# Gated delta-rule attention layer with short convolutions and mixture of experts

A Trainium2 kernel in raw Bass, and a series of changes to it. Each change is traced through the code, then its result is given.

Each turn runs, where `attention` is set, the attention of one sequence of 256 tokens and, where `experts` is set, the expert half of another. TensorE fills eight PSUM banks in the order that `fill_order` lists. `await_fill` waits until `bank_filled` has counted a given fill, and `claim` holds TensorE until the bank's previous contents have been read. ScalarE does the exponentials, `Silu`, copies and the newest tap of the convolutions, VectorE does their other taps and the linked small arithmetic, and GpSimd builds the masks `gm` and `bm` in two alternating halves. Named semaphores such as `gm_ready`, `sq_ready` and `qk_ready` order the engines, and each counts one increment per finished piece.

## The inputs

The reference program's inputs, by name, type and shape:

~~~text
L0_attn_x: float32 [16, 256, 128]
L0_attn_w_q: float32 [128, 1024]
L0_attn_w_k: float32 [128, 1024]
L0_attn_w_v: float32 [128, 2048]
L0_attn_w_a: float32 [128, 16]
L0_attn_w_b: float32 [128, 16]
L0_attn_w_g: float32 [128, 2048]
L0_attn_w_out: float32 [2048, 128]
L0_attn_A_log: float32 [16]
L0_attn_dt_bias: float32 [16]
L0_attn_conv_q: float32 [1024, 4]
L0_attn_conv_k: float32 [1024, 4]
L0_attn_conv_v: float32 [2048, 4]
L0_attn_norm_w: float32 [128]
L0_ffn_gate_w: float32 [8, 128]
L0_ffn_wg: float32 [8, 128, 176]
L0_ffn_wu: float32 [8, 128, 176]
L0_ffn_wd: float32 [8, 176, 128]
L0_ffn_swg: float32 [128, 352]
L0_ffn_swu: float32 [128, 352]
L0_ffn_swd: float32 [352, 128]
~~~

## The kernel

This version passes the check below. Parts that the changes do not touch are left out, as marked.

~~~python
from contextlib import ExitStack
import concourse.bass as bass
from concourse import mybir
F32 = mybir.dt.float32
I32 = mybir.dt.int32
ALU = mybir.AluOpType
ACT = mybir.ActivationFunctionType
AX_X = mybir.AxisListType.X
P = 128
HEADS = 16
DK = 64
DV = 128
TAPS = 4
TILES = 2
TOK = TILES * P
PAD = TAPS - 1
BLOCKS = 2 * HEADS * DK // P
QBLOCKS = BLOCKS // 2
GROUPS = 8
SUPERS = 4
HALF = P // 2
SUB = 16
SUBS = P // SUB
LEVELS = (16, 32)
EXPERTS = 8
INTER = 176
UNIT = 2 * INTER
CHUNKS = EXPERTS // 2 + 1
HID = CHUNKS * UNIT
RSQRT_MAGIC = float(0x5F3759DF)
LN_EPS = 1e-5
L2_EPS = 1e-6
RMS_EPS = 1e-5
Q_SCALE = DK ** -0.5
C_ID, C_LE, C_GT, C_YM = 0, 128, 256, 384
C_IND = C_YM + 64 * len(LEVELS)
C_SUB = C_IND + 4 * HEADS - 2
C_END = C_SUB + SUB * SUB
def build_layer(nc, x, w_q, w_k, w_v, w_a, w_b, w_g, w_out, A_log, dt_bias, conv_q, conv_k, conv_v,
                norm_w, gate_w, wg, wu, wd, swg, swu, swd, consts, out):
    batches = x.shape[0]
    with ExitStack() as ctx:
        def sb(name, shape, dt=F32):
            return ctx.enter_context(nc.sbuf_tensor(name, shape, dt))
        def sem(name):
            return ctx.enter_context(nc.semaphore(name))
# ... lines 47 to 99 left out
        flat_state = state[:, :, :].rearrange("p j d -> p (j d)")
        flat_ktok = ktok[:, :, :].rearrange("p h d -> p (h d)")
        def sub_tile(t, i):
            return t[:, 512 * i:512 * (i + 1)].rearrange("p (q a b) -> p q a b", q=2, a=SUB)
        sub_n, sub_w = sub_tile(flat_state, 0), sub_tile(flat_state, 1)
        sub_t, sub_prod = sub_tile(flat_ktok, 0), flat_ktok[:, 512:1024]
        shape = (GROUPS * 4, SUBS, SUB, SUB)
        sub_in = nc.dram_tensor("sub_in", shape, F32, kind="Internal").ap()
        sub_out_w = nc.dram_tensor("sub_out_w", shape, F32, kind="Internal").ap()
        sub_out_t = nc.dram_tensor("sub_out_t", shape, F32, kind="Internal").ap()
        def by_partition(d):
            return d.rearrange("g b s t -> g (b s t)").rearrange("g (b n) -> (g b) n", b=4)\
                .rearrange("p (q s t) -> p q s t", q=2, s=SUB)
        def heads_of(g):
            q, par = (g % 4) // 2, g % 2
            return [8 * q + par + 2 * k for k in range(4)]
        def by_group(t, g):
            c, q, par = g // 4, (g % 4) // 2, g % 2
            v = t[:, c]
            v = v[:, 8 * q:8 * q + 8]
            if len(v.shape) == 3:
                return v.rearrange("p (k two) d -> p two k d", two=2)[:, par]
            return v.rearrange("p (k two) -> p two k", two=2)[:, par]
        def over_cols(v, n):
            return v.unsqueeze(2).broadcast_to([P, v.shape[1], n])
        def over_heads(v, n):
            return v.unsqueeze(1).broadcast_to([P, n, v.shape[1]])
        banks = [ctx.enter_context(nc.psum_tensor(f"bank{i}", [P, 512], F32)) for i in range(8)]
        units = [(k, c) for k in range(CHUNKS) for c in range(TILES)]
        EARLY_DECAYS = 5
        def merges(experts):
            pairs = []
            for n in LEVELS:
                pairs += [[("Y", n, s), ("Y", n, s + 1)] for s in range(0, SUPERS, 2)]
                pairs += [[("TY", n, s), ("WY", n, s)] for s in range(SUPERS)]
            after = [("vt", 0), ("vt", 4), ("v", 4), ("vt", 1), ("v", 5), ("vt", 5), ("v", 6), None, ("v", 7), ("vt", 2),
                     ("vt", 6), None]
            order = [("v", i) for i in range(4)] + [("gate", i) for i in range(4)]
            if experts:
                order += [("up", 0)]
            for u, (pair, extra) in enumerate(zip(pairs, after), 1):
                order += [pair[0]]
                if experts and u <= len(units):
                    order += [("weigh", u - 1)]
                order += [pair[1]]
                if experts:
                    order += expert_steps(u)
                if extra:
                    order += [extra]
                if experts and u == len(units) + 1:
                    order += [("outputs",)]
            order += [("Y64", 0), ("gate", 4), ("Y64", 1), ("Y64", 2), ("gate", 5), ("Y64", 3), ("vt", 3), ("vt", 7)]
            order += [("W64", 0), ("gate", 6), ("W64", 1), ("ktok", 0), ("W64", 2), ("gate", 7), ("W64", 3), ("ktok", 1)]
            return order
        def expert_steps(u):
            out_ = []
            if u < len(units):
                out_ += [("up", u)]
            if 1 <= u <= len(units):
                out_ += [("flip", u - 1)]
            if 2 <= u < len(units) + 2:
                out_ += [("down", u - 2)]
            return out_
        def all_expert_steps():
            out_ = []
            for u in range(len(units) + 2):
                if 1 <= u <= len(units):
                    out_ += [("weigh", u - 1)]
                out_ += expert_steps(u)
            return out_
        vt_order = [i for what, i, *_ in merges(False) if what == "vt"]
        def banks_of(steps):
            out_ = []
            for what, *at in steps:
                if what == "up":
                    out_ += [("up1", *at), ("up2", *at)]
                elif what == "flip":
                    out_ += [("zT", *at)]
                elif what not in ("down", "weigh"):
                    out_ += [(what, *at)]
            return out_
        def fill_order(attention, experts):
            if not attention:
                return [("hT", 0), ("route", 0)] + [("down_", c) for c in range(TILES)] + banks_of(all_expert_steps())
            order = [("xT", 0), ("ab", 0)]
            order += [("qk", i) for i in range(BLOCKS // 2)]
            if experts:
                order += [("hT", 0), ("route", 0)]
            order += [("gam", 0), ("norms", 0)] + [("decay", g) for g in range(EARLY_DECAYS)]
            order += [("normsT", 0)] + [("decay", g) for g in range(EARLY_DECAYS, GROUPS)]
            order += [("kk", g) for g in range(GROUPS)]
            if experts:
                order += [("down_", c) for c in range(TILES)]
            order += banks_of(merges(experts))
            order += [("y", g) for g in range(4)] + [("state", q) for q in range(2)]
            order += [("ks", g) for g in range(4, 8)]
            order += [("qk_", g) for g in range(4)] + [("o", g) for g in range(4)]
            order += [("qk_", g) for g in range(4, 8)]
            order += [("y", g) for g in range(4, 8)]
            order += [(k, g) for g in range(4, 8) for k in ("o", "qs")]
            order += [("oT", g) for g in range(4)] + [("attn", 0)]
            order += [("oT", g) for g in range(4, 8)] + [("attn", 1)]
# ... lines 202 to 223 left out
        def bank(*key):
            return banks[fill_at[key][0]]
        def full(*key):
            return bank_filled[fill_at[key][0]]
        def await_fill(eng, *key):
            b, t = fill_at[key]
            eng.wait_ge(bank_filled[b], t + 1)
# ... lines 231 to 305 left out
        def level(n):
            return LEVELS.index(n)
# ... lines 308 to 322 left out
        def claim(pe, *key):
            if key in before:
                what, *at = before[key]
                pe.wait_ge(*read_by[what](*at))
        def sm(i, n=32):
            return small[:, i, 0:TILES * n].rearrange("p (c n) -> p c n", c=TILES)
# ... lines 329 to 339 left out
        with nc.Block() as block:
# ... lines 341 to 364 left out
            @block.scalar
            def _(act):
                raw = [
                    (w_o[:, :, :], w_out.rearrange("(h d) n -> d h n", d=DV)),
# ... lines 369 to 371 left out
                for dst, src in raw:
                    act.dma_start(dst, src).then_inc(raw_in, 16)
                act.wait_ge(raw_in, 16 * len(raw))
                nc.scalar.activation(decay_row[:, :], decay_row[:, :], ACT.Exp).then_inc(prep_done, 1)
            @block.vector
            def _(dve):
                nc.vector.memset(wexp[:, :, EXPERTS:EXPERTS + 2], 1.0)
                for e in range(EXPERTS):
                    nc.vector.memset(rank_row[:, e:e + 1], float(EXPERTS - e))
                dve.wait_ge(raw_in, 16 * 3)
                nc.vector.tensor_scalar(w_o[:, :, :], w_o[:, :, :], norm_col[:, 0:1], None, ALU.mult)
                dve.wait_ge(prep_done, 1)
                nc.vector.tensor_scalar(decay_row[:, :], decay_row[:, :], -1.0, None, ALU.mult)
        def turn_of(b_in, b_out):
# ... lines 386 to 392 left out
            def tiles_of_seq(t, b):
                at = slice(b, b + 1) if isinstance(b, int) else bass.ds(b, 1)
                return t[at, :, :].rearrange("o (c p) d -> p (o c) d", p=P)
            with nc.Block() as block:
                @block.sync
                def _(sp):
                    if attention:
                        sp.dma_start(xin[:, :, :], tiles_of_seq(x, b_in)).then_inc(x_loaded, 16)
                        sp.wait_ge(nt_ready, GROUPS)
                        n_rows = nt[:, :, :, :].rearrange("p g k t -> p (g k) t")
                        for k in range(SUBS):
# ... lines 404 to 424 left out
                def _(pe):
                    T = nc.tensor
                    def mm(o, l, r, start=True, stop=True):
                        return T.matmul(o, l, r, start=start, stop=stop)
                    def experts_input():
                        claim(pe, "hT", 0)
                        pe.wait_ge(x2_normed, 1)
                        for c in range(TILES):
                            last = T.transpose(bank("hT", 0)[:, c * P:(c + 1) * P], xn2[:, c, :], ident)
                        last.then_inc(full("hT", 0), 1)
                        claim(pe, "route", 0)
                        pe.wait_ge(hT_ready, 1)
                        for c in range(TILES):
                            last = mm(bank("route", 0)[:, EXPERTS * c:EXPERTS * (c + 1)], hT[:, c * P:(c + 1) * P], w_route[:, :])
                        last.then_inc(full("route", 0), 1)
                    def up(u):
                        k, c = units[u]
                        for what, w in (("up1", w_up1), ("up2", w_up2)):
                            claim(pe, what, u)
                            mm(bank(what, u)[:, 0:UNIT], hT[:, c * P:(c + 1) * P],
                               w[:, UNIT * k:UNIT * (k + 1)]).then_inc(full(what, u), 1)
                    def flip(u):
                        k, c = units[u]
                        claim(pe, "zT", u)
                        pe.wait_ge(z_ready, u + 1)
                        for j in range(3):
                            w = min(P, UNIT - j * P)
                            last = T.transpose(bank("zT", u)[0:w, j * P:(j + 1) * P], zf[u % 2][:, j * P:j * P + w], ident)
                        last.then_inc(full("zT", u), 1)
# ... lines 454 to 465 left out
                    if not attention:
                        experts_input()
                        for c in range(TILES):
                            claim(pe, "down_", c)
# ... lines 470 to 482 left out
                    last.then_inc(full("ab", 0), 1)
                    def project(what, i, w):
                        claim(pe, what, i)
                        for j in range(2):
                            last = mm(bank(what, i)[:, TOK * j:TOK * (j + 1)], w[:, (2 * i + j) * P:(2 * i + j + 1) * P], xT[:, :])
                        last.then_inc(full(what, i), 1)
                    for i in range(BLOCKS // 2):
                        project("qk", i, w_qk)
                    def decays(g):
                        claim(pe, "decay", g)
                        pe.wait_ge(gm_ready, g + 1)
                        mm(bank("decay", g)[:, :], gt_mask, gm[g % 2].rearrange("p h t -> p (h t)")).then_inc(full("decay", g), 1)
                    if experts:
                        experts_input()
                    claim(pe, "gam", 0)
                    pe.wait_ge(g_ready, 1)
                    mm(bank("gam", 0)[:, 0:HEADS], le_mask, g_tok[:, 1, :]).then_inc(full("gam", 0), 1)
                    claim(pe, "norms", 0)
                    for j in range(BLOCKS):
                        pe.wait_ge(sq_ready, j // 2 + 1)
                        at = C_IND + 2 * HEADS - 2 - 2 * j
                        last = mm(bank("norms", 0)[0:2 * HEADS, 0:TOK], con[:, at:at + 2 * HEADS], sq[:, j, :],
                                  start=(j == 0), stop=(j == BLOCKS - 1))
                        if j % 2 and BLOCKS // 2 - EARLY_DECAYS <= j // 2 + 1 < BLOCKS // 2:
                            decays(j // 2 + 1 - (BLOCKS // 2 - EARLY_DECAYS))
                    last.then_inc(full("norms", 0), 1)
                    claim(pe, "normsT", 0)
                    pe.wait_ge(norm_copied, 1)
                    for c in range(TILES):
                        last = T.transpose(bank("normsT", 0)[:, 32 * c:32 * (c + 1)], norm_rows[:, c * P:(c + 1) * P],
                                           con[0:2 * HEADS, C_ID:C_ID + 2 * HEADS])
                    last.then_inc(full("normsT", 0), 1)
                    for g in range(EARLY_DECAYS, GROUPS):
                        decays(g)
                    def head_T(h, c, block0):
                        po = DK * (h % 2)
                        return qkT[po:po + DK, block0 + h // 2, c * P:(c + 1) * P]
                    for g in range(GROUPS):
                        claim(pe, "kk", g)
                        pe.wait_ge(qk_ready, BLOCKS // 2)
                        for k, h in enumerate(heads_of(g)):
                            kT = head_T(h, g // 4, QBLOCKS)
                            last = mm(bank("kk", g)[:, k * P:(k + 1) * P], kT, kT)
                        last.then_inc(full("kk", g), 1)
                    if experts:
                        for c in range(TILES):
                            claim(pe, "down_", c)
                    def fill_v(i):
                        project("v", i, w_val)
                    def fill_gate(i):
                        c, n = i // 4, i % 4
                        claim(pe, "gate", i)
                        mm(bank("gate", i)[:, :], xT[:, c * P:(c + 1) * P],
                           w_gate[:, 512 * n:512 * (n + 1)]).then_inc(full("gate", i), 1)
                    def fill_qk(g):
                        claim(pe, "qk_", g)
                        for k, h in enumerate(heads_of(g)):
                            last = mm(bank("qk_", g)[:, k * P:(k + 1) * P], head_T(h, g // 4, QBLOCKS), head_T(h, g // 4, 0))
                        last.then_inc(full("qk_", g), 1)
                    def fill_ktok(q):
                        claim(pe, "ktok", q)
                        for j in range(4):
                            last = T.transpose(bank("ktok", q)[:, j * P:(j + 1) * P], qkT[:, QBLOCKS + 4 * q + j, 0:P], ident)
                        last.then_inc(full("ktok", q), 1)
                    def fill_vt(i):
                        c, n = i // 4, i % 4
                        claim(pe, "vt", i)
                        pe.wait_ge(vT_ready, 2 * n + 2)
                        for k in range(4):
                            last = T.transpose(bank("vt", i)[:, k * P:(k + 1) * P], vT[:, 4 * n + k, c * P:(c + 1) * P], ident)
                        last.then_inc(full("vt", i), 1)
                    def fill_Y(n, s):
                        claim(pe, "Y", n, s)
                        if level(n) == 0:
                            pe.wait_ge(inv_loaded, 16 * 2 * SUBS)
                        else:
                            pe.wait_ge(t_ready, SUPERS * (level(n) - 1) + s + 1)
                        for i in range(8):
                            for lo in (0, HALF):
# ... lines 562 to 565 left out
                    def fill_TY(n, s):
                        claim(pe, "TY", n, s)
                        pe.wait_ge(y_masked, SUPERS * level(n) + s + 1)
                        if level(n):
                            pe.wait_ge(w_ready, SUPERS * (level(n) - 1) + s + 1)
                        for i in range(8):
                            for lo in (0, HALF):
# ... lines 573 to 575 left out
                    def fill_WY(n, s):
                        claim(pe, "WY", n, s)
                        for i in range(8):
                            for lo in (0, HALF):
                                r = slice(lo, lo + HALF)
                                last = mm(bank("WY", n, s)[r, HALF * i:HALF * (i + 1)], ymid[r, s, i, :], winv[r, s, i, :])
                        last.then_inc(full("WY", n, s), 1)
                    hi, lo_ = slice(HALF, P), slice(0, HALF)
                    done = SUPERS * (len(LEVELS) - 1)
                    def fill_Y64(s):
                        claim(pe, "Y64", s)
                        pe.wait_ge(t_ready, done + s + 1)
                        for i in range(8):
                            last = mm(bank("Y64", s)[hi, HALF * i:HALF * (i + 1)], nt[lo_, 2 * s + i // 4, i % 4, hi], tinv[lo_, s, i, :])
                        last.then_inc(full("Y64", s), 1)
                    def fill_W64(s):
                        claim(pe, "W64", s)
                        pe.wait_ge(y64_ready, s + 1)
                        pe.wait_ge(w_ready, done + s + 1)
                        for i in range(8):
                            last = mm(bank("W64", s)[lo_, HALF * i:HALF * (i + 1)], ymid[hi, s, i, :], nt[hi, 2 * s + i // 4, i % 4, hi])
                        last.then_inc(full("W64", s), 1)
                    fill.update({"v": fill_v, "vt": fill_vt, "Y": fill_Y, "TY": fill_TY, "WY": fill_WY, "Y64": fill_Y64,
                                 "W64": fill_W64, "ktok": fill_ktok, "gate": fill_gate})
# ... lines 600 to 613 left out
                    def attend(g):
                        claim(pe, "o", g)
                        pe.wait_ge(p_ready, g + 1)
                        pe.wait_ge(y_ready, g + 1)
                        for k, h in enumerate(heads_of(g)):
                            last = mm(bank("o", g)[:, k * P:(k + 1) * P], eb[:, g, k, :], ysol[:, g // 4, h, :])
                        last.then_inc(full("o", g), 1)
                    def read_state(what, g, block0):
                        claim(pe, what, g)
                        pe.wait_ge(state_ready, (g - 4) // 2 + 1)
                        for k, h in enumerate(heads_of(g)):
                            po = DK * (h % 2)
                            last = mm(bank(what, g)[:, k * P:(k + 1) * P], head_T(h, 1, block0), state[po:po + DK, h // 2, :])
                        last.then_inc(full(what, g), 1)
# ... lines 628 to 665 left out
                def _(act):
                    A = nc.scalar
                    def copy_hT():
                        await_fill(act, "hT", 0)
                        A.activation(hT, bank("hT", 0)[:, 0:TOK], ACT.Copy).then_inc(hT_ready, 1)
                    def route_exp():
                        act.wait_ge(route_args, 1)
                        A.activation(rt[1], rt[0], ACT.Exp).then_inc(route_exps, 1)
                    def silu_up(u):
                        await_fill(act, "up1", u)
                        if u >= 2:
                            await_fill(act, "zT", u - 2)
                        A.activation(zf[u % 2], bank("up1", u)[:, 0:UNIT], ACT.Silu).then_inc(sg_ready, 1)
                    def copy_zT(u):
                        await_fill(act, "zT", u)
                        if u >= 2:
                            act.wait_ge(zT_used, u - 1)
                        A.activation(zT[u % 2][:, 0:2 * P], bank("zT", u)[:, 0:2 * P], ACT.Copy)
                        w = UNIT - 2 * P
                        A.activation(zT[u % 2][0:w, 2 * P:3 * P], bank("zT", u)[0:w, 2 * P:3 * P],
                                     ACT.Copy).then_inc(zT_ready, 1)
                    if not attention:
                        copy_hT()
                        route_exp()
                        for what, *at in all_expert_steps():
# ... lines 691 to 694 left out
                        return
                    await_fill(act, "xT", 0)
                    A.activation(xT[:, :], bank("xT", 0)[:, 0:TOK], ACT.Copy).then_inc(xT_ready, 1)
                    act.wait_ge(ab_args, 1)
                    A.activation(ab_exp, ab_arg, ACT.Exp, scale=-1.0).then_inc(ab_exps, 1)
                    def newest_tap(what, i, dst, first_block, done):
                        await_fill(act, what, i)
                        for j in range(2):
                            last = A.activation(dst[:, 2 * i + j, :], bank(what, i)[:, TOK * j:TOK * (j + 1)], ACT.Copy,
                                                scale=taps[:, first_block + 2 * i + j, TAPS - 1:TAPS])
                        last.then_inc(done, 1)
                    for i in range(BLOCKS // 2):
                        newest_tap("qk", i, qkT, 0, tap3_done)
                    if experts:
                        copy_hT()
                    for i in range(GROUPS):
                        act.wait_ge(conv_done, i + 1)
                        v = qkT[:, 2 * i:2 * i + 2, :]
                        A.activation(v, v, ACT.Silu).then_inc(qk_ready, 1)
                        act.wait_ge(qk_ready, i + 1)
                        A.activation(sq[:, 2 * i:2 * i + 2, :], v, ACT.Square).then_inc(sq_ready, 1)
                    def decay_exp(g):
                        await_fill(act, "decay", g)
                        A.activation(eb[:, g, :, :].rearrange("p k t -> p (k t)"), bank("decay", g)[:, :],
                                     ACT.Exp).then_inc(decay_ready, 1)
                    await_fill(act, "norms", 0)
                    A.activation(norm_rows[:, :], bank("norms", 0)[0:2 * HEADS, 0:TOK], ACT.Copy).then_inc(norm_copied, 1)
                    await_fill(act, "gam", 0)
                    A.activation(gamma, bank("gam", 0)[:, 0:HEADS], ACT.Exp).then_inc(gamma_ready, 1)
                    for g in range(GROUPS):
                        decay_exp(g)
                    if experts:
                        route_exp()
                    def silu_v(i):
                        act.wait_ge(v_conv_done, i + 1)
                        v = vT[:, 2 * i:2 * i + 2, :]
                        A.activation(v, v, ACT.Silu).then_inc(vT_ready, 1)
                    silus = 0
                    for what, *at in merges(experts):
                        if what == "v":
                            i, = at
                            newest_tap("v", i, vT, BLOCKS, v_tap3)
                            if i >= 4:
                                silu_v(silus)
                                silus += 1
                        elif what == "gate":
                            i, = at
                            c, n = i // 4, i % 4
                            await_fill(act, "gate", i)
                            A.activation(sgate[:, c, 4 * n:4 * n + 4, :].rearrange("p h d -> p (h d)"), bank("gate", i)[:, :],
                                         ACT.Silu).then_inc(sgate_ready, 1)
                        elif what == "up":
                            silu_up(*at)
                        elif what == "flip":
                            copy_zT(*at)
                        elif what == "vt":
                            c, n = at[0] // 4, at[0] % 4
                            while silus < 2 * n + 2:
                                silu_v(silus)
                                silus += 1
                            await_fill(act, "vt", *at)
                            A.activation(vr[:, c, 4 * n:4 * n + 4, :].rearrange("p h d -> p (h d)"), bank("vt", *at)[:, :],
                                         ACT.Copy).then_inc(v_ready, 1)
                        elif what == "Y64":
                            s, = at
                            await_fill(act, "Y64", s)
                            A.activation(ymid[HALF:P, s, :, :].rearrange("p i t -> p (i t)"), bank("Y64", s)[HALF:P, :],
                                         ACT.Copy).then_inc(y64_ready, 1)
                        elif what == "W64":
                            s, = at
                            await_fill(act, "W64", s)
                            A.activation(nt[0:HALF, 2 * s:2 * s + 2, :, HALF:P].rearrange("p a k t -> p (a k) t"),
                                         bank("W64", s)[0:HALF, :].rearrange("p (i t) -> p i t", i=8),
                                         ACT.Copy).then_inc(full_ready, 1)
                    def copy_y(g):
                        await_fill(act, "y", g)
                        A.activation(by_group(ysol, g), bank("y", g)[:, :].rearrange("p (k d) -> p k d", k=4),
                                     ACT.Copy).then_inc(y_ready, 1)
                    def copy_o(g):
                        await_fill(act, "o", g)
                        A.activation(by_group(vr, g), bank("o", g)[:, :].rearrange("p (k d) -> p k d", k=4),
                                     ACT.Copy).then_inc(o_copied, 1)
                    def squares(g):
                        scratch = (winv if g < 4 else tinv)[:, g % 4].rearrange("p i t -> p (i t)")
                        for k, h in enumerate(heads_of(g)):
                            last = A.activation(scratch[:, k * DV:(k + 1) * DV], vr[:, g // 4, h, :], ACT.Square,
                                                accum_out=o_ssq[:, g // 4, h:h + 1])
                        last.then_inc(o_squares, 1)
                    for g in range(4):
                        copy_y(g)
                    for q in range(2):
                        await_fill(act, "state", q)
                        A.activation(state[:, 4 * q:4 * q + 4, :].rearrange("p j d -> p (j d)"), bank("state", q)[:, :],
                                     ACT.Copy).then_inc(state_ready, 1)
                    for g in range(4):
                        copy_o(g)
                    for g in range(4):
                        act.wait_ge(o_copied, g + 1)
                        squares(g)
                    for g in range(4, 8):
# ... lines 795 to 797 left out
                    def copy_oT(g):
                        await_fill(act, "oT", g)
                        A.activation(oT[:, g, :, :].rearrange("p k t -> p (k t)"), bank("oT", g)[:, :],
                                     ACT.Copy).then_inc(oT_ready, 1)
                    for g in range(4, 8):
                        act.wait_ge(o_ready, g - 3)
                        squares(g)
                    for g in range(GROUPS):
                        copy_oT(g)
                @block.vector
                def _(dve):
                    V = nc.vector
                    steps = [0]
                    def link(ins):
                        steps[0] += 1
                        ins.then_inc(dve_step, 1)
                        dve.wait_ge(dve_step, steps[0])
                    def rsqrt(y, z, tmp):
                        link(V.tensor_scalar(tmp.bitcast(I32), z.bitcast(I32), 1, None, ALU.logical_shift_right))
                        link(V.tensor_scalar(y.bitcast(I32), tmp.bitcast(I32), -1.0, RSQRT_MAGIC, ALU.mult, ALU.add))
                        for _ in range(3):
                            link(V.tensor_tensor(tmp, y, y, ALU.mult))
                            link(V.scalar_tensor_tensor(out=tmp, in0=tmp, scalar=-0.5, in1=z, op0=ALU.mult, op1=ALU.mult))
                            link(V.scalar_tensor_tensor(out=y, in0=tmp, scalar=1.5, in1=y, op0=ALU.add, op1=ALU.mult))
# ... lines 822 to 837 left out
                    def row_max(dst, src):
                        link(V.tensor_reduce(out=dst, in_=src, axis=AX_X, op=ALU.max))
                    def row_sum(dst, src):
                        link(V.tensor_reduce(out=dst, in_=src, axis=AX_X, op=ALU.add))
                    def route_logits():
                        await_fill(dve, "route", 0)
                        logits = bank("route", 0)[:, 0:TILES * EXPERTS].rearrange("p (c e) -> p c e", c=TILES)
                        row_max(rtmax, logits)
                        V.tensor_tensor(rt[0], logits, over_cols(rtmax, EXPERTS), ALU.subtract).then_inc(route_args, 1)
# ... lines 847 to 851 left out
                        def pick(dst, scores):
                            row_max(rtmax, scores)
                            link(V.tensor_tensor(dst, scores, over_cols(rtmax, EXPERTS), ALU.is_equal))
                            link(V.tensor_tensor(dst, dst, over_heads(rank_row[:, :], TILES), ALU.mult))
                            row_max(rtmax, dst)
                            link(V.tensor_tensor(dst, dst, over_cols(rtmax, EXPERTS), ALU.is_equal))
# ... lines 858 to 866 left out
                    def expert_unit(u):
                        await_fill(dve, "up2", u)
                        dve.wait_ge(sgw_ready, u + 1)
                        V.tensor_tensor(zf[u % 2], bank("up2", u)[:, 0:UNIT], zf[u % 2], ALU.mult).then_inc(z_ready, 1)
                    def expert_outputs():
                        for c in range(TILES):
                            await_fill(dve, "down_", c)
                            V.tensor_tensor(xn2[:, c, :], bank("down_", c)[:, 0:P], x2[:, c, :], ALU.add).then_inc(out_ready, 1)
# ... lines 875 to 893 left out
                    def conv(what, i, dst, first_block, tap3, step, done):
                        await_fill(dve, what, i)
                        dve.wait_ge(tap3, i + 1)
                        for d in range(1, TAPS):
                            for j in range(2):
# ... lines 899 to 902 left out
                                ins = V.scalar_tensor_tensor(
                                    out=dst[:, blk, d:], in0=bank(what, i)[:, TOK * j:TOK * (j + 1) - d],
                                    scalar=w, in1=dst[:, blk, d:], op0=ALU.mult, op1=ALU.add)
                                if d == TAPS - 1 and j == 1:
                                    ins.then_inc(done, 1)
                                else:
                                    ins.then_inc(step, 1)
                    def conv_qk(i):
                        conv("qk", i, qkT, 0, tap3_done, conv_step, conv_done)
                    def conv_v(i):
                        conv("v", i, vT, BLOCKS, v_tap3, v_conv_step, v_conv_done)
                    conv_qk(0)
                    conv_qk(1)
# ... lines 916 to 921 left out
                    link(V.tensor_scalar(beta_tok, tb, 2.0, None, ALU.mult))
                    link(V.tensor_scalar(t1, e_a, 2.0, None, ALU.add))
                    link(V.reciprocal(t1, t1))
                    link(V.tensor_tensor(t1, t1, e_a, ALU.mult))
                    link(V.tensor_tensor(t2, t1, t1, ALU.mult))
                    link(V.tensor_scalar(t3, t2, 1.0 / 17, None, ALU.mult))
                    for k in (15, 13, 11, 9, 7, 5, 3):
                        link(V.scalar_tensor_tensor(out=t3, in0=t3, scalar=1.0 / k, in1=t2, op0=ALU.add, op1=ALU.mult))
                    link(V.scalar_tensor_tensor(out=t3, in0=t3, scalar=1.0, in1=t1, op0=ALU.add, op1=ALU.mult))
                    link(V.tensor_scalar(lin, lin, 0.0, None, ALU.max))
                    link(V.scalar_tensor_tensor(out=t3, in0=t3, scalar=2.0, in1=lin, op0=ALU.mult, op1=ALU.add))
                    V.tensor_tensor(g_tok, t3, over_heads(decay_row[:, :], TILES), ALU.mult).then_inc(g_ready, 1)
                    if experts:
                        route_logits()
                    for i in range(2, BLOCKS // 2):
                        conv_qk(i)
                    await_fill(dve, "normsT", 0)
                    V.tensor_scalar(z_qk, bank("normsT", 0)[:, 0:64].rearrange("p (c n) -> p c n", c=TILES), L2_EPS, None,
                                    ALU.add).then_inc(norms_read, 1)
                    dve.wait_ge(norms_read, 1)
                    rsqrt(rs_qk, z_qk, sm(16))
                    zk, rk = z_qk[:, :, HEADS:], rs_qk[:, :, HEADS:]
                    link(V.tensor_tensor(m_tok, zk, rk, ALU.mult))
                    link(V.tensor_tensor(b_tok, rk, rk, ALU.mult))
                    V.tensor_tensor(b_tok, b_tok, beta_tok, ALU.mult).then_inc(b_ready, 1)
                    link(V.tensor_scalar(rs_qk[:, :, 0:HEADS], rs_qk[:, :, 0:HEADS], Q_SCALE, None, ALU.mult))
                    dve.wait_ge(gamma_ready, 1)
                    link(V.tensor_scalar(neg_gamma, gamma, -1.0, None, ALU.mult))
                    for g in range(GROUPS):
                        dve.wait_ge(decay_ready, g + 1)
                        dve.wait_ge(bm_ready, g + 1)
                        V.tensor_tensor(eb[:, g], eb[:, g], bm[g % 2], ALU.mult).then_inc(B_ready, 1)
                        await_fill(dve, "kk", g)
                        dve.wait_ge(B_ready, g + 1)
                        V.scalar_tensor_tensor(out=nt[:, g], in0=bank("kk", g)[:, :].rearrange("p (k t) -> p k t", k=4),
                                               scalar=-1.0, in1=eb[:, g], op0=ALU.mult, op1=ALU.mult).then_inc(nt_ready, 1)
                    for g in range(4):
                        q, par = g // 2, g % 2
                        ks = kscale[:, 8 * q:8 * q + 8].rearrange("p (k two) -> p two k", two=2)[:, par]
                        V.tensor_copy(ks, eb[:, g, :, P - 1]).then_inc(kscale_ready, 1)
                    if experts:
                        route_weights()
                    conv_v(0)
# ... lines 965 to 978 left out
                    def as_halves(t):
                        return t.rearrange("p (i t) -> p i t", i=8)
                    def weigh_qk(g):
                        dve.wait_ge(kscale_ready, 4)
                        await_fill(dve, "qk_", g)
                        V.tensor_tensor(eb[:, g], bank("qk_", g)[:, :].rearrange("p (k t) -> p k t", k=4), eb[:, g],
                                        ALU.mult).then_inc(p_ready, 1)
                    for what, *at in merges(experts):
# ... lines 987 to 993 left out
                        elif what == "ktok":
                            q, = at
                            dve.wait_ge(inv_stored, 32)
                            await_fill(dve, "ktok", q)
                            V.tensor_tensor(ktok[:, 8 * q:8 * q + 8, :], bank("ktok", q)[:, :].rearrange("p (h d) -> p h d", h=8),
                                            over_cols(kscale[:, 8 * q:8 * q + 8], DK), ALU.mult).then_inc(ktok_ready, 1)
# ... lines 1000 to 1023 left out
                    for g in range(4, 8):
                        await_fill(dve, "ks", g)
                        dve.wait_ge(r_ready, GROUPS)
                        for k, h in enumerate(heads_of(g)):
                            last = V.scalar_tensor_tensor(out=vr[:, 1, h, :], in0=bank("ks", g)[:, k * P:(k + 1) * P],
# ... lines 1029 to 1033 left out
                    def factors(c):
# ... lines 1035 to 1041 left out
                        link(V.tensor_tensor(f, f, a, ALU.mult))
                    def gate(g):
                        c, q = g // 4, (g % 4) // 2
                        dve.wait_ge(sgate_ready, 4 * c + 2 * q + 2)
                        for h in heads_of(g):
                            last = V.scalar_tensor_tensor(out=vr[:, c, h, :], in0=vr[:, c, h, :], scalar=o_fac[:, c, h:h + 1],
                                                          in1=sgate[:, c, h, :], op0=ALU.mult, op1=ALU.mult)
                        last.then_inc(gated, 1)
# ... lines 1050 to 1061 left out
                    for g in range(4, 8):
                        gate(g)
                    if experts:
                        dve.wait_ge(out_ready, TILES)
                    for c in range(TILES):
# ... lines 1067 to 1069 left out
                def _(pool):
                    G = nc.gpsimd
                    def expert_units():
                        pool.wait_ge(w_exp_ready, 1)
                        for u, (k, c) in enumerate(units):
                            pool.wait_ge(sg_ready, u + 1)
                            z = zf[u % 2].rearrange("p (e i) -> p e i", e=2)
                            G.tensor_tensor(z, z, over_cols(wexp[:, c, 2 * k:2 * k + 2], INTER), ALU.mult).then_inc(sgw_ready, 1)
                    if not attention:
                        expert_units()
                        return
                    for t in (tinv, winv):
                        G.memset(t[:, :, :, :], 0.0).then_inc(inv_zeroed, 1)
                    def keep_later(g):
                        if g >= 2:
                            await_fill(pool, "decay", g - 2)
                        G.tensor_tensor(gm[g % 2], over_heads(le_mask, 4), over_cols(by_group(g_tok, g), P),
                                        ALU.mult).then_inc(gm_ready, 1)
                    pool.wait_ge(g_ready, 1)
                    for g in range(GROUPS):
                        keep_later(g)
                    pool.wait_ge(b_ready, 1)
                    for g in range(GROUPS):
                        if g >= 2:
                            pool.wait_ge(B_ready, g - 1)
                        G.tensor_tensor(bm[g % 2], over_heads(le_mask, 4), over_cols(by_group(b_tok, g), P),
                                        ALU.mult).then_inc(bm_ready, 1)
                    if experts:
                        expert_units()
                    for j, i in enumerate(vt_order):
                        c, n = i // 4, i % 4
                        pool.wait_ge(v_ready, j + 1)
                        v = vr[:, c, 4 * n:4 * n + 4, :]
                        G.tensor_tensor(v, v, over_cols(m_tok[:, c, 4 * n:4 * n + 4], DV), ALU.mult).then_inc(r_ready, 1)
# ... lines 1104 to 1124 left out
_INS = ["L0_attn_x", "L0_attn_w_q", "L0_attn_w_k", "L0_attn_w_v", "L0_attn_w_a", "L0_attn_w_b", "L0_attn_w_g",
# ... lines 1126 to 1128 left out
def kernel(**inputs):
# ... lines 1130 to 1134 left out
    for name in _INS:
        a = np.ascontiguousarray(inputs[name])
        arrays[f"in_{name}"] = a
        args.append(nc.dram_tensor(f"in_{name}", a.shape, mybir.dt.from_np(a.dtype), kind="ExternalInput").ap())
    arrays["in_consts"] = layout_constants()
    args.append(nc.dram_tensor("in_consts", (P, C_END), F32, kind="ExternalInput").ap())
    args.append(nc.dram_tensor("out_x", inputs["L0_attn_x"].shape, F32, kind="ExternalOutput").ap())
# ... lines 1142 to 1145 left out
~~~

## The check

Each version is built for the chip and then run in the instruction-level simulator with its race detector on. The run must end, and the outputs must be finite and agree with the reference within bounds. A version can fail by a data race (a PSUM bank conflict among them), a semaphore race, a deadlock, NaN or inf, wrong values, a read of memory that it has not written, or a refusal by the build. The simulator fills memory that was never written with NaN and refuses most reads of bytes that still belong to an earlier tile.

## Change 1, to the kernel above

~~~diff
--- before.py
+++ after.py
@@ -183,10 +183,11 @@
                 return [("hT", 0), ("route", 0)] + [("down_", c) for c in range(TILES)] + banks_of(all_expert_steps())
             order = [("xT", 0), ("ab", 0)]
             order += [("qk", i) for i in range(BLOCKS // 2)]
+            order += [("gam", 0)] + [("decay", g) for g in range(4)]
             if experts:
                 order += [("hT", 0), ("route", 0)]
-            order += [("gam", 0), ("norms", 0)] + [("decay", g) for g in range(EARLY_DECAYS)]
-            order += [("normsT", 0)] + [("decay", g) for g in range(EARLY_DECAYS, GROUPS)]
+            order += [("norms", 0), ("normsT", 0)]
+            order += [("decay", g) for g in range(4, GROUPS)]
             order += [("kk", g) for g in range(GROUPS)]
             if experts:
                 order += [("down_", c) for c in range(TILES)]
@@ -492,11 +493,13 @@
                         claim(pe, "decay", g)
                         pe.wait_ge(gm_ready, g + 1)
                         mm(bank("decay", g)[:, :], gt_mask, gm[g % 2].rearrange("p h t -> p (h t)")).then_inc(full("decay", g), 1)
-                    if experts:
-                        experts_input()
                     claim(pe, "gam", 0)
                     pe.wait_ge(g_ready, 1)
                     mm(bank("gam", 0)[:, 0:HEADS], le_mask, g_tok[:, 1, :]).then_inc(full("gam", 0), 1)
+                    for g in range(4):
+                        decays(g)
+                    if experts:
+                        experts_input()
                     claim(pe, "norms", 0)
                     for j in range(BLOCKS):
                         pe.wait_ge(sq_ready, j // 2 + 1)
@@ -506,6 +509,7 @@
                         if j % 2 and BLOCKS // 2 - EARLY_DECAYS <= j // 2 + 1 < BLOCKS // 2:
                             decays(j // 2 + 1 - (BLOCKS // 2 - EARLY_DECAYS))
                     last.then_inc(full("norms", 0), 1)
+                    decays(EARLY_DECAYS - 1)
                     claim(pe, "normsT", 0)
                     pe.wait_ge(norm_copied, 1)
                     for c in range(TILES):
~~~

The change lists `gam` and four `decay` fills ahead of `hT` in `fill_order`, moves TensorE's `experts_input()` behind them, and adds `decays` calls before it and after `norms`. Two things are to be checked: whether ScalarE's order of `copy_hT`, `norms`, `gam` and `decay_exp` lets every `claim` be met, and whether TensorE issues each `decay` fill once per entry in `fill_order`.

ScalarE calls `copy_hT()` before its `Silu` loop and then reads `norms`, `gam` and the eight decays. TensorE's `gam` and first four decays wait on `g_ready` and `gm_ready`, and `keep_later(2)` and `keep_later(3)` wait for decays 0 and 1. The predecessors that `claim` waits on come from `before`; the fault at the second place needs none of them.

`EARLY_DECAYS` is still 5. TensorE issues groups 0 to 3 behind `gam`, the `norms` loop issues groups 0 to 4 at j = 5, 7, 9, 11 and 13, and the added line issues group 4 again. The new list has one entry per group, so groups 0 to 4 are filled twice.

Once decay 2 is full, GpSimd's `keep_later(4)` overwrites `gm[0]`. The loop's `decays(0)` reads `gm[0]` and waits for `gm_ready` 1. TensorE has seen 4, through `decays(3)`, and group 4's write makes 5, so read and write are unordered. Group 4's repeat collides likewise with `keep_later(6)`, but it stands behind j = 13, after the read at j = 5.

Verdict: it fails with a data race.

Result: the version failed with a data race.

~~~text
RaceCondition: Single-core race (core 0)
READ(ymid) without proper synchronization with prior op WRITE(ymid) which is Pool instruction #12, but this READ is only synchronized with Pool instructions through #11.
Prior Instruction I-2156 :  PL TensorTensor wait:S[bank_filled5]>=2 out=[dt.float32@ymid_set:[[2048, 128], [1, 512]]] in=[dt.float32@con_set+128:[[830, 128], [0, 4], [1, 128]], dt.float32@small_set+400:[[1664, 128], [2, 4], [0, 128]]] op=AluOpType.mult  update:S[gm_ready]++1
Current Instruction I-208 :  PE Matmult wait:S[gm_ready]>=1 out=[dt.float32@bank3_set:[[512, 128], [1, 512]]] in=[dt.float32@ymid_set:[[2048, 128], [1, 512]], dt.float32@con_set+256:[[830, 128], [1, 128]]] start_tensor_calc=True stop_tensor_calc=True tile_size=(128, 128) tile_position=(0, 0)  update:S[bank_filled3]++1
~~~

## Change 2, to the kernel above

~~~diff
--- before.py
+++ after.py
@@ -126,7 +126,6 @@
             return v.unsqueeze(1).broadcast_to([P, n, v.shape[1]])
         banks = [ctx.enter_context(nc.psum_tensor(f"bank{i}", [P, 512], F32)) for i in range(8)]
         units = [(k, c) for k in range(CHUNKS) for c in range(TILES)]
-        EARLY_DECAYS = 5
         def merges(experts):
             pairs = []
             for n in LEVELS:
@@ -183,10 +182,11 @@
                 return [("hT", 0), ("route", 0)] + [("down_", c) for c in range(TILES)] + banks_of(all_expert_steps())
             order = [("xT", 0), ("ab", 0)]
             order += [("qk", i) for i in range(BLOCKS // 2)]
+            order += [("gam", 0)] + [("decay", g) for g in range(4)]
             if experts:
                 order += [("hT", 0), ("route", 0)]
-            order += [("gam", 0), ("norms", 0)] + [("decay", g) for g in range(EARLY_DECAYS)]
-            order += [("normsT", 0)] + [("decay", g) for g in range(EARLY_DECAYS, GROUPS)]
+            order += [("norms", 0), ("normsT", 0)]
+            order += [("decay", g) for g in range(4, GROUPS)]
             order += [("kk", g) for g in range(GROUPS)]
             if experts:
                 order += [("down_", c) for c in range(TILES)]
@@ -492,19 +492,19 @@
                         claim(pe, "decay", g)
                         pe.wait_ge(gm_ready, g + 1)
                         mm(bank("decay", g)[:, :], gt_mask, gm[g % 2].rearrange("p h t -> p (h t)")).then_inc(full("decay", g), 1)
-                    if experts:
-                        experts_input()
                     claim(pe, "gam", 0)
                     pe.wait_ge(g_ready, 1)
                     mm(bank("gam", 0)[:, 0:HEADS], le_mask, g_tok[:, 1, :]).then_inc(full("gam", 0), 1)
+                    for g in range(4):
+                        decays(g)
+                    if experts:
+                        experts_input()
                     claim(pe, "norms", 0)
                     for j in range(BLOCKS):
                         pe.wait_ge(sq_ready, j // 2 + 1)
                         at = C_IND + 2 * HEADS - 2 - 2 * j
                         last = mm(bank("norms", 0)[0:2 * HEADS, 0:TOK], con[:, at:at + 2 * HEADS], sq[:, j, :],
                                   start=(j == 0), stop=(j == BLOCKS - 1))
-                        if j % 2 and BLOCKS // 2 - EARLY_DECAYS <= j // 2 + 1 < BLOCKS // 2:
-                            decays(j // 2 + 1 - (BLOCKS // 2 - EARLY_DECAYS))
                     last.then_inc(full("norms", 0), 1)
                     claim(pe, "normsT", 0)
                     pe.wait_ge(norm_copied, 1)
@@ -512,7 +512,7 @@
                         last = T.transpose(bank("normsT", 0)[:, 32 * c:32 * (c + 1)], norm_rows[:, c * P:(c + 1) * P],
                                            con[0:2 * HEADS, C_ID:C_ID + 2 * HEADS])
                     last.then_inc(full("normsT", 0), 1)
-                    for g in range(EARLY_DECAYS, GROUPS):
+                    for g in range(4, GROUPS):
                         decays(g)
                     def head_T(h, c, block0):
                         po = DK * (h % 2)
@@ -705,23 +705,23 @@
                         last.then_inc(done, 1)
                     for i in range(BLOCKS // 2):
                         newest_tap("qk", i, qkT, 0, tap3_done)
-                    if experts:
-                        copy_hT()
                     for i in range(GROUPS):
                         act.wait_ge(conv_done, i + 1)
                         v = qkT[:, 2 * i:2 * i + 2, :]
                         A.activation(v, v, ACT.Silu).then_inc(qk_ready, 1)
-                        act.wait_ge(qk_ready, i + 1)
-                        A.activation(sq[:, 2 * i:2 * i + 2, :], v, ACT.Square).then_inc(sq_ready, 1)
+                    await_fill(act, "gam", 0)
+                    A.activation(gamma, bank("gam", 0)[:, 0:HEADS], ACT.Exp).then_inc(gamma_ready, 1)
                     def decay_exp(g):
                         await_fill(act, "decay", g)
                         A.activation(eb[:, g, :, :].rearrange("p k t -> p (k t)"), bank("decay", g)[:, :],
                                      ACT.Exp).then_inc(decay_ready, 1)
+                    for g in range(4):
+                        decay_exp(g)
+                    if experts:
+                        copy_hT()
                     await_fill(act, "norms", 0)
                     A.activation(norm_rows[:, :], bank("norms", 0)[0:2 * HEADS, 0:TOK], ACT.Copy).then_inc(norm_copied, 1)
-                    await_fill(act, "gam", 0)
-                    A.activation(gamma, bank("gam", 0)[:, 0:HEADS], ACT.Exp).then_inc(gamma_ready, 1)
-                    for g in range(GROUPS):
+                    for g in range(4, GROUPS):
                         decay_exp(g)
                     if experts:
                         route_exp()
@@ -931,8 +931,6 @@
                     link(V.tensor_scalar(lin, lin, 0.0, None, ALU.max))
                     link(V.scalar_tensor_tensor(out=t3, in0=t3, scalar=2.0, in1=lin, op0=ALU.mult, op1=ALU.add))
                     V.tensor_tensor(g_tok, t3, over_heads(decay_row[:, :], TILES), ALU.mult).then_inc(g_ready, 1)
-                    if experts:
-                        route_logits()
                     for i in range(2, BLOCKS // 2):
                         conv_qk(i)
                     await_fill(dve, "normsT", 0)
@@ -947,6 +945,8 @@
                     link(V.tensor_scalar(rs_qk[:, :, 0:HEADS], rs_qk[:, :, 0:HEADS], Q_SCALE, None, ALU.mult))
                     dve.wait_ge(gamma_ready, 1)
                     link(V.tensor_scalar(neg_gamma, gamma, -1.0, None, ALU.mult))
+                    if experts:
+                        route_logits()
                     for g in range(GROUPS):
                         dve.wait_ge(decay_ready, g + 1)
                         dve.wait_ge(bm_ready, g + 1)
@@ -1085,8 +1085,15 @@
                             await_fill(pool, "decay", g - 2)
                         G.tensor_tensor(gm[g % 2], over_heads(le_mask, 4), over_cols(by_group(g_tok, g), P),
                                         ALU.mult).then_inc(gm_ready, 1)
-                    pool.wait_ge(g_ready, 1)
-                    for g in range(GROUPS):
+                    for i in range(BLOCKS // 2):
+                        pool.wait_ge(qk_ready, i + 1)
+                        G.tensor_tensor(sq[:, 2 * i:2 * i + 2, :], qkT[:, 2 * i:2 * i + 2, :], qkT[:, 2 * i:2 * i + 2, :],
+                                        ALU.mult).then_inc(sq_ready, 1)
+                        if i == 0:
+                            pool.wait_ge(g_ready, 1)
+                        if i < 4:
+                            keep_later(i)
+                    for g in range(4, GROUPS):
                         keep_later(g)
                     pool.wait_ge(b_ready, 1)
                     for g in range(GROUPS):
~~~

The change moves the squares into `sq` to GpSimd, brings `gam` and four decays ahead of the expert input on TensorE and ScalarE, delays `route_logits`, and reorders `fill_order`. Two things are to be checked: whether the waits on `qk_ready`, `gm_ready`, `sq_ready` and `hT_ready` form no cycle across the engines, and whether TensorE's fills follow the new `fill_order`, each issued once.

ScalarE's `Silu` loop waits only for `conv_done`, and `conv` waits for its bank and `tap3_done`, so `qk_ready` reaches 8. GpSimd's square i waits for `qk_ready` i + 1, while `keep_later(2)` and `keep_later(3)` wait for decays 0 and 1. TensorE's decay g waits for `gm_ready` g + 1, which `keep_later(g)` supplies. So decays 0 to 3 and eight `sq_ready` increments follow. ScalarE next reads `gam` and decays 0 to 3, all issued before `hT`, and reaches `copy_hT()`, which meets TensorE's wait for `hT_ready`. `norms`, `norm_copied` and `normsT` follow. VectorE's `route_logits()` then waits for a bank filled before `norms`, and on VectorE no wait for a decay stands in front of it. If `fill_at` deals the eight banks out in turn, the next fill to claim `route`'s bank is eight entries later, a `kk`, so that claim points backward too. The waits form no cycle.

`fill_order` now reads `gam`, decays 0 to 3, `hT`, `route`, `norms`, `normsT`, decays 4 to 7. TensorE issues that sequence: `range(4)` and `range(4, GROUPS)` cover the eight groups once, and the calls inside the `norms` loop are gone. ScalarE's `Square` into `sq` is gone too, so each slice of `sq` is written and counted once.

Verdict: it passes the check.

Result: the version passed the check.

## Change 3, on top of change 2

~~~diff
--- before.py
+++ after.py
@@ -133,7 +133,7 @@
                 pairs += [[("TY", n, s), ("WY", n, s)] for s in range(SUPERS)]
             after = [("vt", 0), ("vt", 4), ("v", 4), ("vt", 1), ("v", 5), ("vt", 5), ("v", 6), None, ("v", 7), ("vt", 2),
                      ("vt", 6), None]
-            order = [("v", i) for i in range(4)] + [("gate", i) for i in range(4)]
+            order = [("v", i) for i in range(4)] + [("gate", i) for i in range(GROUPS)]
             if experts:
                 order += [("up", 0)]
             for u, (pair, extra) in enumerate(zip(pairs, after), 1):
@@ -147,8 +147,8 @@
                     order += [extra]
                 if experts and u == len(units) + 1:
                     order += [("outputs",)]
-            order += [("Y64", 0), ("gate", 4), ("Y64", 1), ("Y64", 2), ("gate", 5), ("Y64", 3), ("vt", 3), ("vt", 7)]
-            order += [("W64", 0), ("gate", 6), ("W64", 1), ("ktok", 0), ("W64", 2), ("gate", 7), ("W64", 3), ("ktok", 1)]
+            order += [("Y64", s) for s in range(SUPERS)] + [("vt", 3), ("vt", 7)]
+            order += [("W64", 0), ("W64", 1), ("ktok", 0), ("W64", 2), ("W64", 3), ("ktok", 1)]
             return order
         def expert_steps(u):
             out_ = []
~~~

The change moves `gate` steps 4 to 7 in `merges` from among the `Y64` and `W64` steps to directly after the first four gates. Two things are to be checked: whether the second tile of `sgate` may be written at the earlier point without touching data still in use, and whether every engine that walks `merges` can meet its `claim` and `await_fill` waits in the new order.

Gate step i writes `sgate[:, c, 4 * n:4 * n + 4, :]` with c = i // 4, so steps 4 to 7 fill the second tile. VectorE reads it in `gate(4)` to `gate(7)`, which wait for `sgate_ready` 6 or 8. The steps still run in the order 0 to 7, so 6 covers heads 0 to 7 of that tile and 8 covers the rest. ScalarE's gate steps follow its `gamma` exponential, which needs `gam` and so this turn's `g_ready`. VectorE produces `g_ready` behind the previous turn's `gate` calls, in a queue that the Trainium skill's PSUM page calls strict FIFO. The old tile has been read by then, and no printed line gives `sgate` another use.

`fill_order` uses `banks_of(merges(experts))`, and ScalarE and VectorE loop over `merges(experts)`, so the orders move together. `fill_gate` has `claim` as its only wait, and ScalarE's gate step waits only for that fill. A `claim` waits for the reader of an earlier key, which stands earlier in the same list or before it. The remaining `Y64`, `W64`, `vt` and `ktok` steps keep their relative order, so every wait points backward.

Verdict: it passes the check.

Result: the version passed the check.

## Change 4, to the kernel above

~~~diff
--- before.py
+++ after.py
@@ -512,7 +512,7 @@
                         last = T.transpose(bank("normsT", 0)[:, 32 * c:32 * (c + 1)], norm_rows[:, c * P:(c + 1) * P],
                                            con[0:2 * HEADS, C_ID:C_ID + 2 * HEADS])
                     last.then_inc(full("normsT", 0), 1)
-                    for g in range(EARLY_DECAYS, GROUPS):
+                    for g in range(4, GROUPS):
                         decays(g)
                     def head_T(h, c, block0):
                         po = DK * (h % 2)
@@ -705,8 +705,6 @@
                         last.then_inc(done, 1)
                     for i in range(BLOCKS // 2):
                         newest_tap("qk", i, qkT, 0, tap3_done)
-                    if experts:
-                        copy_hT()
                     for i in range(GROUPS):
                         act.wait_ge(conv_done, i + 1)
                         v = qkT[:, 2 * i:2 * i + 2, :]
~~~

The change starts TensorE's decay loop after `normsT` at group 4 and removes the `copy_hT()` call that precedes the `Silu` loop in ScalarE's attention path. Two things are to be checked: whether the `decay` fills for group 4 match the single entry in `fill_order`, and whether `hT` is written and `hT_ready` incremented before TensorE's wait in `experts_input` when `experts` is set.

`EARLY_DECAYS` is 5, so the `norms` loop issues `decays` for groups 0 to 4 at j = 5, 7, 9, 11 and 13. The loop after `normsT` now begins at 4, so group 4 is issued twice against one `("decay", 4)` in `fill_order`. The first issue satisfies `await_fill(pool, "decay", g - 2)` in `keep_later(6)`, and GpSimd writes `gm[0]`. The second `decays(4)` reads `gm[0]` and waits for `gm_ready` 5, while group 6's write is the seventh increment. Nothing orders the two, and the matmul can take group 6's masks for group 4.

`copy_hT()` writes `hT` and increments `hT_ready`. The attention path loses its call, while `experts_input()` keeps `pe.wait_ge(hT_ready, 1)`, so with `experts` set TensorE stops there. This is a second fault. The expert half finishes a sequence whose attention an earlier turn has done, so the first turn has attention alone, does not call `experts_input()`, and meets the unordered read of `gm[0]` first.

Verdict: it fails with a data race.

Result: the version failed with a data race.

~~~text
RaceCondition: Single-core race (core 0)
READ(ymid) without proper synchronization with prior op WRITE(ymid) which is Pool instruction #14, but this READ is only synchronized with Pool instructions through #12.
Prior Instruction I-2148 :  PL TensorTensor wait:S[bank_filled0]>=3 out=[dt.float32@ymid_set:[[2048, 128], [1, 512]]] in=[dt.float32@con_set+128:[[830, 128], [0, 4], [1, 128]], dt.float32@small_set+408:[[1664, 128], [2, 4], [0, 128]]] op=AluOpType.mult  update:S[gm_ready]++1
Current Instruction I-235 :  PE Matmult wait:S[gm_ready]>=5 out=[dt.float32@bank0_set:[[512, 128], [1, 512]]] in=[dt.float32@ymid_set:[[2048, 128], [1, 512]], dt.float32@con_set+256:[[830, 128], [1, 128]]] start_tensor_calc=True stop_tensor_calc=True tile_size=(128, 128) tile_position=(0, 0)  update:S[bank_filled0]++1
~~~

## Change 5, to the kernel above

~~~diff
--- before.py
+++ after.py
@@ -134,7 +134,7 @@
                 pairs += [[("TY", n, s), ("WY", n, s)] for s in range(SUPERS)]
             after = [("vt", 0), ("vt", 4), ("v", 4), ("vt", 1), ("v", 5), ("vt", 5), ("v", 6), None, ("v", 7), ("vt", 2),
                      ("vt", 6), None]
-            order = [("v", i) for i in range(4)] + [("gate", i) for i in range(4)]
+            order = [("v", i) for i in range(4)] + [("gate", i) for i in range(GROUPS)]
             if experts:
                 order += [("up", 0)]
             for u, (pair, extra) in enumerate(zip(pairs, after), 1):
@@ -148,8 +148,8 @@
                     order += [extra]
                 if experts and u == len(units) + 1:
                     order += [("outputs",)]
-            order += [("Y64", 0), ("gate", 4), ("Y64", 1), ("Y64", 2), ("gate", 5), ("Y64", 3), ("vt", 3), ("vt", 7)]
-            order += [("W64", 0), ("gate", 6), ("W64", 1), ("ktok", 0), ("W64", 2), ("gate", 7), ("W64", 3), ("ktok", 1)]
+            order += [("Y64", s) for s in range(SUPERS)] + [("vt", 3), ("vt", 7)]
+            order += [("W64", 0), ("W64", 1), ("ktok", 0), ("W64", 2), ("W64", 3), ("ktok", 1)]
             return order
         def expert_steps(u):
             out_ = []
~~~

The change lists all eight `gate` steps near the head of `merges` and takes gates 4 to 7 out of the `Y64` and `W64` sequence. Two things are to be checked: whether TensorE, ScalarE and `fill_order` all take the bank order from this one list so that their waits can be met, and whether `sgate[:, 1]` is free for writing that early.

`fill_order` extends its list by `banks_of(merges(experts))`, ScalarE and VectorE loop over `merges(experts)`, and `fill.update` gives TensorE its functions by step name, `fill_gate` among them. `GROUPS` is 8, so the head now lists gates 0 to 7, and the tail lists none: eight entries in all, as in the kernel above. `fill_gate(i)` multiplies `xT` by `w_gate` and waits only in `claim`; ScalarE's step waits only for that fill. A `claim` waits for the reader of the bank's earlier key, and that reader stands earlier in the list or before it. The other steps keep their relative order, so no step waits for a later one.

Steps 4 to 7 write `sgate[:, 1]`, and `gate(4)` to `gate(7)` read it after `sgate_ready` 6 or 8, counts that the unchanged order 0 to 7 still makes right. For the previous turn's readers, ScalarE's gate steps follow `gamma`, hence `gam`, hence `g_ready`. VectorE issues `g_ready` behind those readers, and the Trainium skill's PSUM page calls its queue strict FIFO. No printed line gives `sgate` another use, so the tile is free.

Verdict: it passes the check.

Result: the version passed the check.

## Change 6, on top of change 3

~~~diff
--- before.py
+++ after.py
@@ -715,13 +715,11 @@
                         await_fill(act, "decay", g)
                         A.activation(eb[:, g, :, :].rearrange("p k t -> p (k t)"), bank("decay", g)[:, :],
                                      ACT.Exp).then_inc(decay_ready, 1)
-                    for g in range(4):
-                        decay_exp(g)
-                    if experts:
-                        copy_hT()
                     await_fill(act, "norms", 0)
                     A.activation(norm_rows[:, :], bank("norms", 0)[0:2 * HEADS, 0:TOK], ACT.Copy).then_inc(norm_copied, 1)
-                    for g in range(4, GROUPS):
+                    await_fill(act, "gam", 0)
+                    A.activation(gamma, bank("gam", 0)[:, 0:HEADS], ACT.Exp).then_inc(gamma_ready, 1)
+                    for g in range(GROUPS):
                         decay_exp(g)
                     if experts:
                         route_exp()
@@ -931,6 +929,8 @@
                     link(V.tensor_scalar(lin, lin, 0.0, None, ALU.max))
                     link(V.scalar_tensor_tensor(out=t3, in0=t3, scalar=2.0, in1=lin, op0=ALU.mult, op1=ALU.add))
                     V.tensor_tensor(g_tok, t3, over_heads(decay_row[:, :], TILES), ALU.mult).then_inc(g_ready, 1)
+                    if experts:
+                        route_logits()
                     for i in range(2, BLOCKS // 2):
                         conv_qk(i)
                     await_fill(dve, "normsT", 0)
~~~

The change removes `copy_hT()` and the split decay loop from ScalarE's attention path, places a `gam` exponential after `norm_copied`, and adds a `route_logits()` call before VectorE's remaining `conv_qk` calls. Two things are to be checked: whether VectorE's wait for `route` can be met before `conv_qk(2)` onward has run, and whether `hT_ready` is incremented for TensorE's wait in `experts_input`.

`route_logits()` begins with `await_fill(dve, "route", 0)` and now stands before `conv_qk(2)`. GpSimd's third square waits for `qk_ready` 3, hence `conv_done` 3, hence `conv_qk(2)`. `keep_later(2)` stands behind that square, `decays(2)` waits for `gm_ready` 3, and `experts_input()`, which fills `route`, stands behind `decays(2)`. With `experts` set this circle closes.

`copy_hT()` is gone from the attention path, so `hT_ready` also lacks its increment. Both faults need `experts`; the expert half finishes a sequence whose attention an earlier turn has done, so the first turn has attention alone.

That turn fails already. The version it starts from writes `gamma` directly after the `Silu` loop, and the diff adds a second exponential into `gamma` below `norm_copied`. Between them ScalarE waits for `norms`, which `sq_ready` orders behind the eighth `Silu` only, and for `gam`, already counted. No wait covers the first exponential, so the two writes are unordered. While the bank holds `gam` both store equal values, but the race detector reports two unordered writes whatever they store.

Verdict: it fails with a data race.

Result: the version failed with a data race.

~~~text
RaceCondition: Single-core race (core 0)
WRITE(small) without proper synchronization with prior op WRITE(small) which is Activation instruction #31, but this WRITE is only synchronized with Activation instructions through #30.
Prior Instruction I-1259 : ACT Activation wait:S[bank_filled2]>=2 out=[dt.float32@small_set+768:[[1664, 128], [1, 16]]] in=[dt.float32@bank2_set:[[512, 128], [1, 16]], 0, 1, 0] func=ActivationFunctionType.Exp  update:S[gamma_ready]++1
Current Instruction I-1263 : ACT Activation wait:S[bank_filled2]>=2 out=[dt.float32@small_set+768:[[1664, 128], [1, 16]]] in=[dt.float32@bank2_set:[[512, 128], [1, 16]], 0, 1, 0] func=ActivationFunctionType.Exp  update:S[gamma_ready]++1
~~~
